# A change to a kernel

A Trainium2 kernel in Tile. Each change is traced through the code before it is run; then its result is given, and at the end why.

## The inputs

From the reference program:

~~~python
kernel_name = 'mk_gnn_resnorm_d1_gnn_r8_36cd62'
_drawn_inputs = setup_inputs
def setup_inputs(seed: int=0):
    np.random.seed(seed)
    _w = jnp.asarray
    def _rec_inputs():
        import jax
        import jax.numpy as jnp
        _gk = jax.random.key(seed)
        x = -0.000202 + 1 * jax.random.normal(jax.random.fold_in(_gk, 1), (12500, 128), jnp.float32)
        _s = jax.random.randint(jax.random.fold_in(_gk, 2), (100000,), 0, 12500, jnp.int32)
        _d = jax.random.randint(jax.random.fold_in(_gk, 3), (100000,), 0, 12500, jnp.int32)
        _loop = jnp.arange(12500, dtype=jnp.int32)
        src = jnp.concatenate([_s, _d, _loop])
        dst = jnp.concatenate([_d, _s, _loop])
        _o = jnp.argsort(dst, stable=True)
        src = src[_o]
        dst = dst[_o]
        edge_attr_128 = -4.21973e-05 + 0.999841 * jax.random.normal(jax.random.fold_in(_gk, 11), (212500, 128), jnp.float32)
        return (x, src, dst, edge_attr_128)
    x, src, dst, edge_attr_128 = _rec_inputs()
    def _L0_gnn_setup():
        import jax, jax.numpy as jnp
        import numpy as np
        NUM_HEADS = 8
        BN_EPS = 1e-05
        ATTN_EPS = 1e-06
        key = jax.random.key(seed)
        N, E, D = (6250, 75000, 128)
        ks = jax.random.split(key, 7)
        s = 1.0 / np.sqrt(D).astype(np.float32)
        return {'x': jax.random.normal(ks[0], (N, D), jnp.float32), 'edge_attr': jax.random.normal(ks[1], (E, D), jnp.float32), 'WQ': jax.random.normal(ks[2], (D, D), jnp.float32) * s, 'WK': jax.random.normal(ks[3], (D, D), jnp.float32) * s, 'WV': jax.random.normal(ks[4], (D, D), jnp.float32) * s, 'WE': jax.random.normal(ks[5], (D, D), jnp.float32) * s, 'bn_gamma': jnp.ones((D,), jnp.float32), 'bn_beta': jnp.zeros((D,), jnp.float32), 'edge_index': jax.random.randint(ks[6], (2, E), 0, N, dtype=jnp.int32)}
    _L0_gnn_all = _L0_gnn_setup()
    _L0_gnn_in = {k: v for k, v in _L0_gnn_all.items() if k in ('WQ', 'WK', 'WV', 'WE', 'bn_gamma', 'bn_beta')}
    del _L0_gnn_all
    return {'x': x, 'src': src, 'dst': dst, 'edge_attr_128': edge_attr_128, 'L0_gnn_WQ': _L0_gnn_in['WQ'], 'L0_gnn_WK': _L0_gnn_in['WK'], 'L0_gnn_WV': _L0_gnn_in['WV'], 'L0_gnn_WE': _L0_gnn_in['WE'], 'L0_gnn_bn_gamma': _L0_gnn_in['bn_gamma'], 'L0_gnn_bn_beta': _L0_gnn_in['bn_beta']}
def setup_inputs(seed=0):
    import zlib
    import numpy as np
    out = dict(_drawn_inputs(seed))
    spreads = {'L0_gnn_bn_gamma': (1.0, 0.2), 'L0_gnn_bn_beta': (0.0, 0.1)}
    factors = {}
    for name, (base, spread) in spreads.items():
        noise = np.random.default_rng([zlib.crc32(name.encode()), seed]).standard_normal(out[name].shape)
        drawn = base * np.exp(spread * noise) if base else spread * noise
        out[name] = jnp.asarray(drawn.astype(out[name].dtype))
    for name, factor in factors.items():
        out[name] = (out[name] * factor).astype(out[name].dtype)
    return out
~~~

## The kernel

This version passes the check below.

~~~python
from contextlib import ExitStack
import concourse.bass as bass
import concourse.tile as tile
from concourse import mybir
from concourse.bass import ds
from concourse._compat import with_exitstack
F32 = mybir.dt.float32
BF16 = mybir.dt.bfloat16
U8 = mybir.dt.uint8
I32 = mybir.dt.int32
AF = mybir.ActivationFunctionType
OP = mybir.AluOpType
AX = mybir.AxisListType
ET = mybir.EngineType
P = 128
H = 8
DH = 16
W = P + H
G = 8
U = 4
WN = 64
CH = 512
NSLOT = 8
NX = 8
EARLY = 4
RUN = 64
FIRST_ROW = 8
ROW_LAG = 3
ROW_STREAMS = (("SP", 16),)
RQ = 4
LAST = [3, 2]
def plan(N, T):
    n, r = divmod(T - sum(LAST), U)
    sizes = [U] * n + [r] * (r > 0) + list(LAST)
    assert n > 1 and len(sizes) % 2 == 0
    starts = [sum(sizes[:g]) for g in range(len(sizes))]
    cuts = list(range(0, N - 64, CH)) + [N - 64, N]
    due = {}
    thr = [0.0] * len(sizes)
    for j, c in enumerate(cuts[1:]):
        need = (c + (64 if c < N - CH else 24)) * T
        g = next((g for g, t in enumerate(starts) if t * N >= need), None)
        if g is not None:
            due.setdefault(g, []).append(j)
            thr[g] = float(c)
    return sizes, starts, cuts, due, thr
def row_plan(sizes):
    full = sizes.count(U) // 2
    used, plan_ = set(), []
    for _, n in ROW_STREAMS:
        groups, end = [], 0
        while True:
            end += P
            g = FIRST_ROW + -(-end // n) - 1 + ROW_LAG
            while g in used:
                g += 1
            if g >= full:
                break
            used.add(g)
            groups.append(g)
        plan_.append(groups)
    return plan_
def row_table(sp, sizes, starts):
    import numpy as np
    out = []
    for (_, n), groups in zip(ROW_STREAMS, row_plan(sizes)):
        ids = np.concatenate([sp[:, starts[2 * g] + G - 1] for g in groups])
        blocks = -(-len(ids) // (P * n))
        pad = np.zeros((blocks * P * n,), np.int32)
        pad[:len(ids)] = ids
        out.append(pad.reshape(blocks, P, n).transpose(1, 0, 2).reshape(P, blocks * n))
    return np.ascontiguousarray(np.concatenate(out, axis=1))
@with_exitstack
def gnn_kernel(
    ctx: ExitStack,
    tc: tile.TileContext,
    x: bass.AP,
    xT: bass.AP,
    src: bass.AP,
    rsrc: bass.AP,
    dst: bass.AP,
    dstb: bass.AP,
    eaT: bass.AP,
    wq: bass.AP,
    wk: bass.AP,
    wv: bass.AP,
    we: bass.AP,
    gamma: bass.AP,
    beta: bass.AP,
    thr: bass.AP,
    out: bass.AP,
    slow_only: bool = False,
):
    nc = tc.nc
    N, D = out.shape
    T = src.shape[1]
    NW = dstb.shape[1]
    usizes, ustarts, cuts, due, _ = plan(N, T)
    NG = NW // 2
    sizes = [usizes[2 * g] + usizes[2 * g + 1] for g in range(NG)]
    starts = [ustarts[2 * g] for g in range(NG)]
    NCH = len(cuts) - 1
    assert D == P and NW == len(usizes)
    ctx.enter_context(tc.manual_schedule())
    consts = ctx.enter_context(tc.tile_pool(name="consts", bufs=1))
    dram = ctx.enter_context(tc.tile_pool(name="dram", bufs=1, space=bass.MemoryType.DRAM))
    rows = ctx.enter_context(tc.tile_pool(name="rows", bufs=1))
    lps = ExitStack()
    pps = ExitStack()
    psp = pps.enter_context(tc.tile_pool(name="psum", bufs=1, space=bass.MemoryType.PSUM))
    wp = lps.enter_context(tc.tile_pool(name="work", bufs=2))
    tps = ExitStack()
    tab = tps.enter_context(tc.tile_pool(name="table", bufs=1))
    late = []
    kvd = dram.tile([N, 2 * P], F32, name="kvd")
    relT = dram.tile([T, P], BF16, name="relT")
    small_ps = psp.tile([P, 4, P], F32, name="ps_m", bufs=1)
    sum_ps = psp.tile([P, 4 * P], F32, name="ps_a", bufs=1)
    iota_ps, spare_ps = small_ps[:, 2, :], sum_ps[:, W:W + P]
    def exp_ps(g):
        c = (g % 2) * G * H
        return small_ps[:, 3, c:c + G * H].rearrange("p (t h) -> p t h", h=H)
    nxg = min(NX, sum(k == G for k in sizes))
    srcs = consts.tile([P, T], I32, name="srcs")
    nc.scalar.dma_start(srcs[:, :nxg * G], src[:, :nxg * G])
    w_kv = consts.tile([P, 2 * P], F32, name="w_kv")
    nc.sync.dma_start(w_kv[:, :P], wk)
    nc.sync.dma_start(w_kv[:, P:], wv)
    hx = consts.tile([P, N + P], F32, name="hx")
    cut = RUN * U
    loaded = [0]
    def load_xT(upto):
        while loaded[0] < min(upto, N):
            c = loaded[0]
            n = min(512 if c < 1024 else 1024, N - c)
            nc.sync.dma_start(hx[:, c:c + n], xT[:, c:c + n])
            loaded[0] += n
    load_xT(1024)
    base_i = consts.tile([P, NW], I32, name="base_i")
    rel_i = consts.tile([P, T], I32, name="rel_i")
    rel = rel_i.bitcast(F32)
    w_q = consts.tile([P, P], F32, name="w_q")
    w_e = consts.tile([P, P], F32, name="w_e")
    gb = consts.tile([P, 2], F32, name="gb")
    def load_rest():
        nc.scalar.dma_start(base_i, bass.AP(tensor=dstb.tensor, offset=dstb.offset, ap=[[0, P], [1, NW]]))
        nc.scalar.dma_start(rel_i[:, :cut], dst[:, :cut])
        nc.scalar.dma_start(row_ids, rsrc)
        nc.scalar.dma_start(w_q, wq)
        nc.scalar.dma_start(w_e, we)
        nc.scalar.dma_start(srcs[:, nxg * G:cut], src[:, nxg * G:cut])
    def load_last():
        nc.scalar.dma_start(rel_i[:, cut:], dst[:, cut:])
        nc.scalar.dma_start(srcs[:, cut:], src[:, cut:])
        nc.scalar.dma_start(gb[:, 0:1], gamma)
        nc.scalar.dma_start(gb[:, 1:2], beta)
    io_i = wp.tile([P, 4, P], I32, name="xt", bufs=2)[:, 0, :]
    nc.gpsimd.iota(io_i, pattern=[[1, P]], base=0, channel_multiplier=0)
    pi_i = consts.tile([P, 1], I32, name="pi_i")
    nc.gpsimd.iota(pi_i, pattern=[[0, 1]], base=0, channel_multiplier=1)
    nc.vector.tensor_copy(iota_ps, io_i)
    piota = consts.tile([P, 1], F32, name="piota")
    nc.vector.tensor_copy(piota, pi_i)
    ident = consts.tile([P, P], F32, name="ident")
    nc.vector.tensor_scalar(ident, iota_ps, piota, None, op0=OP.is_equal)
    wiota = consts.tile([P, 1], F32, name="wiota")
    nc.vector.tensor_copy(wiota[:WN], piota[:WN])
    nc.vector.tensor_scalar(wiota[WN:], piota[WN:], float(-WN), None, op0=OP.add)
    cent = consts.tile([P, P], F32, name="cent")
    nc.vector.tensor_scalar(cent, ident, -1.0 / P, None, op0=OP.add)
    ones = consts.tile([P, 1], F32, name="ones")
    nc.vector.memset(ones, 1.0)
    ones_row = consts.tile([1, P], F32, name="ones_row")
    nc.vector.memset(ones_row, 1.0)
    eps = consts.tile([P, 1], F32, name="eps")
    nc.vector.memset(eps, 1e-5)
    nc.vector.memset(hx[:, N:], 0.0)
    stats = consts.tile([P, NCH, 6], F32, name="stats")
    KV, XG, SLOT, PAIR = {}, {}, {}, {}
    free = list(range(NSLOT))
    pending = list(range(nxg, NG))
    table = [False]
    steady = [False]
    def slot(i):
        return rows.tile([P, 2 * G * P], F32, name=f"slot{i}")
    def kv_view(g, t):
        SLOT[g] = t[0]
        v = t[1].rearrange("p (g d) -> p g d", d=2 * P)
        KV[g] = lambda a, b, c, n=P: (v[:, a:b, c:c + n] if g not in by_row or b < G else
                                      by_row[g][:, :, c:c + n])
    def gather(out, table, e):
        return nc.gpsimd.indirect_dma_start(out=out, out_offset=None, in_=table,
                                            in_offset=bass.IndirectOffsetOnAxis(ap=srcs[:, e:e + 1], axis=0))
    queued = []
    def issue(n=0):
        while len(queued) > n:
            f, *a = queued.pop(0)
            f(*a)
    def pace(step):
        if queued:
            f, *a = queued.pop(0)
            tc.add_manual_dep(f(*a).ins, step.ins.name,
                              mybir.DependencyInfo(mybir.DependencyClass.Sync, mybir.DependencyReason.DATA),
                              reason="pace")
    by_row, fill = {}, {}
    cols = 0
    for (_, n), groups in zip(ROW_STREAMS, row_plan(usizes)):
        tot = len(groups) * P
        for q in range(-(-tot // n)):
            at = (q % P, cols + q // P * n, min(n, tot - q * n))
            fill.setdefault(FIRST_ROW + q, []).append(at + (groups, q * n))
        cols += -(-tot // (P * n)) * n
        by_row.update({g: None for g in groups})
    row_ids = consts.tile([P, cols], I32, name="row_ids")
    kvb = kvd.bitcast(U8).rearrange("n d -> (n d)")
    def parts(g, a, b):
        return [(a, b - 1), (b - 1, b)] if g in by_row and b == G else [(a, b)]
    def fetch_rows(g):
        for p, c, n, groups, at in fill.get(g, []):
            _, offs = nc.values_load_multi_w_load_instructions(
                row_ids[p:p + 1, c:c + n], engines=(ET.SP,), min_val=0, max_val=(N - 1) * 8 * P,
                skip_runtime_bounds_check_because="node ids")
            for r, off in enumerate(offs, at):
                k = groups[r // P]
                if r % P == 0:
                    by_row[k] = late[0].tile([P, 1, 2 * P], F32, name="byrow", bufs=2)
                nc.sync.dma_start(by_row[k][r % P:r % P + 1, 0, :].bitcast(U8), kvb[ds(off, 8 * P)].unsqueeze(0))
    def load_kv():
        while free and pending and table[0]:
            g = pending.pop(0)
            i = free.pop(0)
            kv_view(g, (i, slot(i)))
            for j in range(sizes[g] - (g in by_row)):
                queued.append((gather, KV[g](j, j + 1, 0, 2 * P).rearrange("p a d -> p (a d)"), kvd,
                               starts[g] + j))
            if not steady[0]:
                issue()
    for g in range(nxg):
        if g % 2 == 0:
            PAIR[g // 2] = free.pop(0)
            t = slot(PAIR[g // 2])
        XG[g] = t[:, (g % 2) * G * P:(g % 2 + 1) * G * P].rearrange("p (g d) -> p g d", d=P)
        for j in range(G):
            queued.append((gather, XG[g][:, j, :], x, g * G + j))
    for _ in range(11):
        f, *a = queued.pop(0)
        f(*a)
    turn = [0]
    def evac(o, i, act=None):
        turn[0] += 1
        if act or (act is None and turn[0] % 2):
            return nc.scalar.activation(o, i, AF.Copy)
        return nc.vector.tensor_copy(o, i)
    def wide():
        t = psp.tile([P, 4, P], F32, name=("ps_e", "ps_q")[turn[0] % 2], bufs=2)
        return t.rearrange("p (a b) d -> p a (b d)", b=2)
    def turned():
        return psp.tile([P, 4, P], F32, name="ps_t", bufs=2)
    XT = {}
    def turn_x(g, a, act=None):
        XT[g, a] = wp.tile([P, 4, P], F32, name="xt", bufs=2)
        ps = turned()
        for j in range(4):
            nc.tensor.transpose(ps[:, j, :], XG[g][:, a + j, :], ident)
        evac(XT[g, a], ps, act)
    def project(g, a, ps_kv, act=None):
        for c in (0, 2):
            ps = ps_kv()
            for j in (0, 1):
                nc.tensor.matmul(ps[:, j, :], XT[g, a][:, c + j, :], w_kv, start=True, stop=True)
            evac(KV[g](a + c, a + c + 2, 0, 2 * P), ps, act)
        if a and (g % 2 or g == nxg - 1):
            free.append(PAIR[g // 2])
            load_kv()
    def within(f, g):
        return f(g) if 0 <= g < NG else None
    runs = []
    for w, k in enumerate(usizes):
        if runs and runs[-1][2] == k and runs[-1][1] - runs[-1][0] < RUN:
            runs[-1][1] = w + 1
        else:
            runs.append([w, w + 1, k])
    def vw(a, r):
        return a[:, ustarts[r[0]]:ustarts[r[0]] + (r[1] - r[0]) * r[2]].rearrange("p (g k) -> p g k", k=r[2])
    def bc(a, r):
        return a[:, r[0]:r[1], None].to_broadcast([P, r[1] - r[0], r[2]])
    base_f = consts.tile([P, NW], F32, name="base_f")
    lim = consts.tile([P, NW], F32, name="lim")
    keep = consts.tile([P, NG], F32, name="keep")
    carry = consts.tile([P, NG], F32, name="carry")
    def locate():
        nc.vector.tensor_copy(base_f, base_i)
        nc.vector.tensor_sub(lim[:, :NW - 1], base_f[:, 1:], base_f[:, :NW - 1])
        nc.vector.memset(lim[:, NW - 1:], float(P))
        of = lim.rearrange("p (g h) -> p g h", h=2)
        for h in (0, 1):
            r = slice(h * WN, (h + 1) * WN)
            nc.vector.tensor_scalar(keep[r], of[r, :, h], wiota[r], None, op0=OP.is_gt)
            nc.vector.tensor_scalar(carry[r], of[r, :, h], wiota[r], None, op0=OP.is_equal)
        nc.vector.tensor_scalar(lim, lim, WN - 0.5, None, op0=OP.min)
    def place(r):
        nc.vector.tensor_copy(vw(rel, r), vw(rel_i, r))
        nc.vector.tensor_tensor(vw(rel, r), vw(rel, r), bc(base_f, r), op=OP.subtract)
        end = ustarts[r[0]] + (r[1] - r[0]) * r[2]
        for t in range(ustarts[r[0]], end, P):
            n = min(P, end - t)
            ps = spare_ps
            nc.tensor.transpose(ps[:n], rel[:, t:t + n], ident)
            row = wp.tile([P, P], BF16, name="relrow", bufs=2)
            nc.vector.tensor_copy(row[:n], ps[:n])
            nc.scalar.dma_start(relT[t:t + n, :], row[:n])
    RB = {}
    def load_quad(q):
        t = late[0].tile([P, RQ, U * P], BF16, name="rbq", bufs=2)
        for h in (0, 1):
            at = ustarts[2 * RQ * q + h] * P
            nc.sync.dma_start(t[h * WN:(h + 1) * WN], bass.AP(
                tensor=relT.tensor, offset=relT.offset + at, ap=[[0, WN], [G * P, RQ], [1, U * P]]))
        for k in range(RQ):
            RB[RQ * q + k] = t[:, k, :]
    quads = range(-(-2 * FIRST_ROW // RQ), sizes.count(G) // RQ)
    def load_rel(g):
        if g // RQ in quads:
            return
        RB[g] = wp.tile([P, U * P], BF16, name="rb", bufs=3)
        for h in (0, 1):
            t, n = ustarts[2 * g + h], usizes[2 * g + h]
            nc.sync.dma_start(RB[g][h * WN:(h + 1) * WN, :n * P],
                              bass.AP(tensor=relT.tensor, offset=relT.offset + t * P, ap=[[0, WN], [1, n * P]]))
    mv = consts.tile([P, 2], F32, name="mv")
    ab = consts.tile([P, 2], F32, name="ab")
    def norm_factors():
        nc.vector.bn_aggr(mv, stats)
        nc.scalar.activation(ab[:, 0:1], mv[:, 1:2], AF.Sqrt, bias=eps)
        nc.vector.reciprocal(ab[:, 0:1], ab[:, 0:1])
        nc.vector.tensor_mul(ab[:, 0:1], ab[:, 0:1], gb[:, 0:1])
        nc.vector.tensor_mul(ab[:, 1:2], ab[:, 0:1], mv[:, 0:1])
        nc.vector.tensor_sub(ab[:, 1:2], gb[:, 1:2], ab[:, 1:2])
    warm = consts.tile([P, 1], F32, name="warm")
    bad = consts.tile([P, len(runs) + 1], F32, name="bad")
    bad_i = consts.tile([1, 1], I32, name="bad_i")
    def check(i):
        if i < len(runs):
            tmp = wp.tile([P, 4, P], F32, name="xt", bufs=2).rearrange("p a b -> p (a b)")[:, :RUN * U] \
                .rearrange("p (g k) -> p g k", k=U)
            r = runs[i]
            v = tmp[:, :r[1] - r[0], :r[2]]
            nc.vector.tensor_tensor(v, vw(rel, r), bc(lim, r), op=OP.is_gt)
            nc.vector.scalar_tensor_tensor(v, vw(rel, r), 0.0, v, op0=OP.is_lt, op1=OP.add,
                                           accum_out=bad[:, i:i + 1])
        elif i == len(runs):
            t, thr_s = (wp.tile([P, 4, P], F32, name="xt", bufs=2).rearrange("p a b -> p (a b)")[0:1, :NW]
                        for _ in range(2))
            assert NW <= 4 * P
            nc.sync.dma_start(thr_s, thr)
            nc.vector.memset(bad[:, i:], 0.0)
            nc.vector.tensor_tensor(t, base_f[0:1, :], thr_s, op=OP.is_lt)
            nc.vector.tensor_reduce(bad[0:1, i:], t, axis=AX.X, op=OP.add)
        elif i == len(runs) + 1:
            t = wp.tile([P, 1], F32, name="bad1", bufs=1)
            nc.vector.tensor_reduce(t, bad, axis=AX.X, op=OP.add)
            if slow_only:
                nc.vector.memset(t, 1.0)
            ps = spare_ps
            nc.tensor.matmul(ps[0:1, 0:1], t, ones, start=True, stop=True)
            nc.vector.tensor_copy(bad_i, ps[0:1, 0:1])
    B4 = 4 * P
    NY = -(-N // B4)
    XR = {}
    todo = list(range(NY))
    def width(i):
        return min(B4, N - i * B4)
    def load_x():
        t = slot(free.pop(0))
        for k in range(4):
            if todo:
                i = todo.pop(0)
                XR[i] = t[:, k * B4:(k + 1) * B4]
                nc.sync.dma_start(XR[i][:, :width(i)], xT[:, i * B4:i * B4 + width(i)])
    EA, OH, OT, Q3, XW, BASE, MSG, QE, OS, AT, AGG, WT, PW = ({} for _ in range(13))
    def nt(g):
        return sizes[g]
    def halves(g):
        return [(0, usizes[2 * g]), (usizes[2 * g], nt(g))]
    def load(g):
        n = nt(g)
        EA[g] = wp.tile([P, G, P], F32, name="ea", bufs=3)
        nc.sync.dma_start(EA[g][:, :n, :].rearrange("p a b -> p (a b)"),
                          eaT[:, starts[g] * P:(starts[g] + n) * P])
    def project_main(g):
        half = [tab.tile([P, 4, 2 * P], F32, name="t", bufs=4) for _ in range(2)]
        KV[g] = lambda a, b, c, n=P: half[a // 4][:, a % 4:a % 4 + b - a, c:c + n]
        turn_x(g, 0, True)
        turn_x(g, 4, True)
        yield
        for a in (0, 4):
            project(g, a, lambda: turned().rearrange("p (a b) d -> p a (b d)", b=2), True)
            yield
    def q_window(g):
        _, BASE[g] = nc.values_load_multi_w_load_instructions(
            base_i[0:1, 2 * g:2 * g + 2], engines=(ET.Activation,), min_val=0, max_val=N,
            skip_runtime_bounds_check_because="node ids")
        XW[g] = wp.tile([P, P], F32, name="xw", bufs=8)
        for h in (0, 1):
            nc.scalar.activation(XW[g][:, h * WN:(h + 1) * WN], hx[:, ds(BASE[g][h], WN)], AF.Copy)
    def onehot(g):
        n, m = usizes[2 * g], usizes[2 * g + 1]
        t = wp.tile([P, U * P + U * WN], F32, name="oh", bufs=2)
        one = t[:, :n * P].rearrange("p (a b) -> p a b", b=P)
        two = t[:, U * P:U * P + m * WN].rearrange("p (a b) -> p a b", b=WN)
        OH[g] = [one[:, j, :] for j in range(n)] + [two[:, j, :] for j in range(m)]
        r = rel[:, starts[g]:starts[g] + nt(g)]
        nc.vector.tensor_tensor(one, iota_ps[:, None, :].to_broadcast([P, n, P]),
                                r[:, :n, None].to_broadcast([P, n, P]), op=OP.is_equal)
        nc.vector.tensor_scalar(one[:, :, WN], r[:, :n], lim[:, 2 * g:2 * g + 1], None, op0=OP.is_equal)
        nc.vector.tensor_tensor(two, iota_ps[:, None, :WN].to_broadcast([P, m, WN]),
                                r[:, n:, None].to_broadcast([P, m, WN]), op=OP.is_equal)
    def turned_onehot(g):
        OT[g] = wp.tile([P, U * P], BF16, name="ot", bufs=2)
        if usizes[2 * g] == usizes[2 * g + 1] == U:
            nc.vector.tensor_scalar(OT[g], RB[g], wiota, None, op0=OP.is_equal)
        else:
            for h in (0, 1):
                r, m = slice(h * WN, (h + 1) * WN), usizes[2 * g + h] * P
                nc.vector.tensor_scalar(OT[g][r, :m], RB[g][r, :m], wiota[r], None, op0=OP.is_equal)
    PQ, QR = {}, {}
    def q_mm(g):
        PQ[g] = small_ps[:, 0, :]
        return nc.tensor.matmul(PQ[g], XW[g], w_q, start=True, stop=True)
    def q_hi(g):
        Q3[g] = wp.tile([P, 3, P], BF16, name="q3", bufs=2)
        nc.scalar.activation(Q3[g][:, 0, :], PQ[g], AF.Copy, scale=0.25)
    def q_mid(g):
        QR[g] = wp.tile([P, P], F32, name="qr", bufs=1)
        nc.vector.scalar_tensor_tensor(QR[g], PQ[g], 0.25, Q3[g][:, 0, :], op0=OP.mult, op1=OP.subtract)
        nc.scalar.activation(Q3[g][:, 1, :], QR[g], AF.Copy)
    def q_lo(g):
        nc.vector.tensor_sub(Q3[g][:, 2, :], QR[g], Q3[g][:, 1, :])
    def ehqe(g):
        QE[g], WT[g] = [], []
        for a, b in halves(g):
            eh = psp.tile([P, U * P], F32, name="ps_e", bufs=2)[:, :(b - a) * P]
            nc.tensor.matmul(eh, w_e, EA[g][:, a:b, :].rearrange("p a b -> p (a b)"), start=True, stop=True)
            t = wp.tile([P, U * P], F32, name="wt", bufs=2)
            nc.scalar.activation(t[:, :(b - a) * P], eh, AF.Copy)
            WT[g].append(t)
            QE[g].append(psp.tile([P, U * P], F32, name="ps_q", bufs=2)[:, :(b - a) * P])
        for k in range(3):
            for h, (a, b) in enumerate(halves(g)):
                r = slice(h * WN, (h + 1) * WN)
                nc.tensor.matmul(QE[g][h], Q3[g][r, k, :], OT[g][r, :(b - a) * P], start=(k == 0), stop=(k == 2))
    def both(g, h):
        a, b = halves(g)[h]
        t = WT[g][h][:, :(b - a) * P]
        nc.vector.tensor_tensor(t, t, QE[g][h], op=OP.mult)
    def turn_back(g):
        PW[g] = []
        for h, (a, b) in enumerate(halves(g)):
            ps = turned()
            for j in range(b - a):
                nc.tensor.transpose(ps[:, j, :], WT[g][h][:, j * P:(j + 1) * P], ident)
            PW[g].append(ps)
    PR, SS, RZ = {}, {}, {}
    def products(g):
        PR[g] = wp.tile([P, G, P], F32, name="p", bufs=1)
        for i, (a, b) in enumerate(halves(g)):
            for c, d in parts(g, a, b):
                nc.vector.tensor_tensor(PR[g][:, c:d, :], KV[g](c, d, 0), PW[g][i][:, c - a:d - a, :], op=OP.mult)
    def scores(g):
        n = nt(g)
        SS[g] = wp.tile([P, G, H], F32, name="s", bufs=1)
        nc.vector.tensor_reduce(SS[g][:, :n, :], PR[g][:, :n, :].rearrange("p t (h d) -> p t h d", d=DH),
                                axis=AX.X, op=OP.add)
    def clip_exp(g):
        n = nt(g)
        nc.vector.tensor_scalar(SS[g][:, :n, :], SS[g][:, :n, :], 5.0, -5.0, op0=OP.min, op1=OP.max)
        MSG[g] = wp.tile([P, G, W], F32, name="msg", bufs=2)
        nc.scalar.activation(exp_ps(g)[:, :n, :], SS[g][:, :n, :], AF.Exp)
        nc.scalar.activation(MSG[g][:, :n, P:], SS[g][:, :n, :], AF.Exp)
    def message(g):
        for a, b in (halves(g) if g < nxg and g not in SLOT else parts(g, 0, sizes[g])):
            nc.vector.tensor_tensor(
                MSG[g][:, a:b, :P].rearrange("p t (h d) -> p t h d", d=DH),
                KV[g](a, b, P).rearrange("p t (h d) -> p t h d", d=DH),
                exp_ps(g)[:, a:b, :, None].to_broadcast([P, b - a, H, DH]), op=OP.mult)
        if g in SLOT:
            free.append(SLOT[g])
            load_kv()
    def gather_sum(g):
        AGG[g] = sum_ps[:, :W]
        n = usizes[2 * g]
        for j in [*range(n - 1), *range(n, nt(g)), n - 1]:
            if g and j == n - 1:
                nc.tensor.matmul(AGG[g][0:1, :], carry[WN:, g - 1:g], OS[g - 1][WN:], start=False, stop=False)
            nc.tensor.matmul(AGG[g][WN if j >= n else 0:], OH[g][j], MSG[g][:, j, :], start=(j == 0),
                             stop=(j == n - 1))
    def sums_out(g):
        OS[g] = wp.tile([P, W], F32, name="os", bufs=2)
        nc.scalar.activation(OS[g], AGG[g], AF.Copy)
    def denom(g):
        RZ[g] = wp.tile([P, H], F32, name="rz", bufs=2)
        nc.vector.tensor_scalar(RZ[g], OS[g][:, P:], 1e-6, None, op0=OP.add)
    def recip(g):
        nc.vector.reciprocal(RZ[g], RZ[g])
    def attn(g):
        AT[g] = wp.tile([P, P], F32, name="at", bufs=1)
        nc.vector.scalar_tensor_tensor(
            AT[g].rearrange("p (h d) -> p h d", d=DH), OS[g][:, :P].rearrange("p (h d) -> p h d", d=DH),
            keep[:, g:g + 1], RZ[g][:, :, None].to_broadcast([P, H, DH]), op0=OP.mult, op1=OP.mult)
    NEW = {}
    def add_x(g):
        NEW[g] = ps = (psp.tile([P, 4, P], F32, name="ps_t", bufs=2)[:, 0, :] if NG - 3 <= g < NG - 1 else
                       small_ps[:, 1, :])
        nc.tensor.matmul(ps, AT[g], ident, start=True, stop=False)
        return nc.tensor.matmul(ps, ident, XW[g], start=False, stop=True)
    def x_out(g):
        for h in (0, 1):
            nc.scalar.activation(hx[:, ds(BASE[g][h], WN)], NEW[g][:, h * WN:(h + 1) * WN], AF.Copy)
    def bn_part(j):
        nc.vector.bn_stats(stats[:, j, :], hx[:, cuts[j]:cuts[j + 1]])
    NB = -(-N // P)
    def table_rows(b):
        t = tab.tile([P, 4, 2 * P], F32, name="t", bufs=4)
        for q in range(b, min(b + 4, NB), 2):
            ps = wide()
            m = min(2, NB - q)
            for i in range(m):
                n = min(P, N - (q + i) * P)
                nc.tensor.matmul(ps[:n, i, :], hx[:, (q + i) * P:(q + i) * P + n], w_kv, start=True, stop=True)
            fl = min(m, N // P - q)
            if fl:
                step = evac(t[:, q - b:q - b + fl, :], ps[:, :fl, :])
            if fl < m:
                nc.vector.tensor_copy(t[:n, q - b + fl, :], ps[:n, fl, :])
        full = min(4, N // P - b)
        if full > 0:
            nc.sync.dma_start(kvd[b * P:(b + full) * P, :].rearrange("(c p) d -> p c d", p=P), t[:, :full, :])
        if b + 4 > N // P and N % P:
            r0 = N // P * P
            nc.sync.dma_start(kvd[r0:N, :], t[:N - r0, N // P - b, :])
        while len(queued) > max(0, nxg * G - 11 - 11 * (b // 4 + 1) // 5):
            pace(step)
    NQ = -(-NB // 4)
    early = min(EARLY, nxg)
    piece = {}
    for k in range(2 * early):
        piece.setdefault(3 + k * (NQ - 4) // (2 * early), []).append((k // 2, 4 * (k % 2)))
    def both_halves(g):
        both(g, 0)
        both(g, 1)
    steps = [[(locate,)], [(place, runs[0])], [(q_window, 0), (q_window, 1)], [(q_mm, 0), (q_hi, 0)],
             [(q_mid, 0), (load_rel, 0)], [(q_lo, 0), (load, 0)], [(q_mm, 1), (q_hi, 1), (load_rel, 1)],
             [(q_mid, 1), (q_window, 2)], [(q_lo, 1), (load_rel, 2)], [(load, 1)], [(turned_onehot, 0)],
             [(turned_onehot, 1)], [], [(ehqe, 0), (both_halves, 0)], [(turn_back, 0), (q_mm, 2), (q_hi, 2)],
             [(q_mid, 2)]]
    first_step = NQ - len(steps) - 1
    assert first_step > 3 and max(piece) < first_step + 14
    for q in range(NQ):
        load_xT((q + 5) * 4 * P)
        if q == 2:
            load_rest()
        for g, a in piece.get(q, []):
            if a == 0:
                i = free.pop(0)
                kv_view(g, (i, slot(i)))
            turn_x(g, a)
        table_rows(4 * q)
        for g, a in piece.get(q, []):
            project(g, a, wide)
        k = q - first_step
        if 0 <= k < len(steps):
            for f, *a in steps[k]:
                f(*a)
    while queued:
        f, *a = queued.pop(0)
        f(*a)
    table[0] = True
    load_kv()
    ehqe(1)
    onehot(0)
    within(load, 2)
    turned_onehot(2)
    load_rel(3)
    q_window(3)
    load_rel(4)
    load(3)
    done = set()
    first_check, every = NG // 8, max(1, NG // (2 * len(runs) + 4))
    assert first_check + every * (len(runs) + 1) < NG
    steady[0] = True
    def bn_parts(a, b):
        for w in range(a, b):
            for j in due.get(w, []):
                bn_part(j)
                done.add(j)
    AHEAD = [0, 1, 2, 3, 4, 5, 6, 12, 18]
    RING = ["ps_e", "ps_e", "ps_q", "ps_q", "ps_t", "ps_t", "ps_a", "ps_m"]
    def blocks(i):
        n = width(i)
        return [(k, min(P, n - k * P)) for k in range(-(-n // P))]
    def part_of_x(i, ps):
        for k, m in blocks(i):
            nc.tensor.matmul(ps[:m, k, :], XR[i][:, k * P:k * P + m], cent, start=(k == 0), stop=False)
    PX = {}
    def ahead(i):
        if i in AHEAD:
            r = RING[i % len(RING)]
            PX[i] = psp.tile([P, 4, P], F32, name=r, bufs=RING.count(r))
            part_of_x(i, PX[i])
    for g in range(NG):
        within(load, g + 4)
        within(load_rel, g + 5)
        if (g + 6) % RQ == 0 and (g + 6) // RQ in quads:
            load_quad((g + 6) // RQ)
        fetch_rows(g)
        within(products, g)
        if g == NG - 1:
            ahead(2)
            ahead(3)
        within(both_halves, g + 1)
        step = within(add_x, g - 3)
        step = within(q_mm, g + 3) or step
        if step is not None and queued:
            pace(step)
        issue()
        within(gather_sum, g - 1)
        if g + 1 < nxg and g + 1 not in SLOT:
            for _ in project_main(g + 1):
                pass
        if g == NG - 2:
            ahead(0)
            ahead(1)
        within(turn_back, g + 1)
        within(scores, g)
        within(clip_exp, g)
        within(q_hi, g + 3)
        within(x_out, g - 3)
        within(sums_out, g - 1)
        within(q_lo, g + 2)
        within(denom, g - 2)
        within(recip, g - 2)
        within(attn, g - 2)
        within(q_window, g + 4)
        within(turned_onehot, g + 3)
        within(ehqe, g + 2)
        within(q_mid, g + 3)
        if g == NG - 1:
            add_x(g - 2)
        within(message, g)
        within(onehot, g + 1)
        if g == 2:
            load_last()
        for r in runs[1:]:
            if g == max(4, r[0] // 2 - 12):
                place(r)
        if g >= first_check and (g - first_check) % every == 0:
            check((g - first_check) // every)
        while free and todo and not pending:
            load_x()
        if g == NG - 2:
            flag = [nc.values_load(bad_i[0:1, 0:1], min_val=0, max_val=1 << 20,
                                   skip_runtime_bounds_check_because="a count")]
        bn_parts(2 * g - 5, 2 * g - 3)
        if g == 4:
            nc.vector.tensor_scalar(row_ids, row_ids, 8 * P, None, op0=OP.mult)
        if g == FIRST_ROW - 1:
            tps.close()
            late.append(tps.enter_context(tc.tile_pool(name="late", bufs=1)))
    last = NG - 1
    nc.scalar.activation(warm, eps, AF.Sqrt)
    gather_sum(last)
    x_out(last - 2)
    denom(last - 1)
    recip(last - 1)
    attn(last - 1)
    add_x(last - 1)
    sums_out(last)
    x_out(last - 1)
    denom(last)
    recip(last)
    attn(last)
    bn_parts(2 * last - 3, 2 * last + 1)
    add_x(last)
    for i in (4, 5, 6):
        ahead(i)
    x_out(last)
    for j in range(NCH):
        if j not in done:
            bn_part(j)
    norm_factors()
    tps.close()
    lps.close()
    pairs = [[i] for i in range(min(2, NY))] + [list(range(i, min(i + 2, NY))) for i in range(2, NY - 1, 2)]
    if pairs[-1][-1] < NY - 1:
        pairs.append([NY - 1])
    if len(pairs[-1]) > 1 and width(NY - 1) < B4:
        pairs[-1:] = [[NY - 2], [NY - 1]]
    on_vector = {i for i in range(8, NY, 2) if width(i) == B4 and i not in AHEAD}
    by_reduce = {0, 2} | {i for i in range(3, NY, 2) if width(i) == B4}
    def last_stage(fin, bank, PX):
        Y, PY, V = {}, {}, {}
        pick = fin.tile([P, P], BF16, name="pick", bufs=1)
        nc.gpsimd.memset(pick, 0.0)
        for r in (0, 32, 64):
            nc.gpsimd.memset(pick[r:r + 1], 1.0)
        shift = fin.tile([P, P], BF16, name="shift", bufs=1)
        scaled_cent = fin.tile([P, P], F32, name="scaled_cent", bufs=1)
        def residual(i):
            c, n = i * B4, width(i)
            if i in AHEAD:
                return
            Y[i] = fin.tile([P, B4], F32, name="y", bufs=8)
            y, h = Y[i][:, :n], hx[:, c:c + n]
            if i in on_vector:
                nc.vector.scalar_tensor_tensor(y, h, ab[:, 0:1], XR[i][:, :n], op0=OP.mult, op1=OP.add)
            else:
                nc.gpsimd.tensor_scalar(y, h, ab[:, 0:1], ab[:, 1:2], op0=OP.mult, op1=OP.add)
                nc.gpsimd.tensor_tensor(y, y, XR[i][:, :n], op=OP.add)
        def split_shift():
            ps = bank(7)[:65, 0, :]
            nc.tensor.matmul(ps, ab[:, 1:2].to_broadcast([P, 65]), cent, start=True, stop=True)
            rest = fin.tile([P, P], F32, name="rest", bufs=1)
            mid = fin.tile([P, P], BF16, name="mid", bufs=1)
            nc.scalar.activation(shift[:65], ps, AF.Copy)
            nc.vector.tensor_sub(rest[:65], ps, shift[:65])
            nc.scalar.activation(mid[:65], rest[:65], AF.Copy)
            nc.scalar.activation(shift[32:33], mid[32:33], AF.Copy)
            nc.vector.tensor_sub(shift[64:65], rest[64:65], mid[64:65])
        def centred(i):
            PY[i] = ps = PX[i] if i in PX else bank(i)
            c, full = i * B4, i in AHEAD
            if i == 0:
                split_shift()
            if full:
                if i not in PX:
                    part_of_x(i, ps)
                for k, m in blocks(i):
                    nc.tensor.matmul(ps[:m, k, :], hx[:, c + k * P:c + k * P + m], scaled_cent, start=False,
                                     stop=False)
            if i < 2:
                nc.tensor.matmul(ps, ab[:, 1:2].to_broadcast([P, P]), cent[:, None, :].to_broadcast([P, 4, P]),
                                 start=False, stop=True)
            elif full or i in on_vector:
                nc.tensor.matmul(ps, pick[:65], shift[:65, None, :].to_broadcast([65, 4, P]), start=not full,
                                 stop=full)
            if not full:
                whole = i in on_vector
                for k, m in blocks(i):
                    nc.tensor.matmul(ps[:m, k, :], Y[i][:, k * P:k * P + m], cent, start=not whole,
                                     stop=(k == 3 or not whole))
        def spread(p):
            nb = len(blocks(p[-1]))
            return V[p[0]][:, :len(p), :nb, 0]
        def variance(p):
            v = fin.tile([P, 2, 4, 1], F32, name="v", bufs=4)
            V[p[0]] = v
            if blocks(p[-1])[-1][1] < P:
                nc.vector.memset(v, 1.0)
            for h, i in sorted(enumerate(p), key=lambda e: e[1] not in by_reduce):
                if i in by_reduce:
                    sq4 = fin.tile([P, 4, P], F32, name="sq4", bufs=2)
                    nc.scalar.activation(sq4, PY[i], AF.Square, scale=P ** -0.5)
                    nc.vector.tensor_reduce(v[:, h, :, 0], sq4, axis=AX.X, op=OP.add)
                else:
                    sq = fin.tile([P, P], F32, name="sq")
                    for k, m in blocks(i):
                        nc.scalar.activation(sq[:m], PY[i][:m, k, :], AF.Square, scale=P ** -0.5,
                                             accum_out=v[:m, h, k, :])
            nc.scalar.activation(spread(p), spread(p), AF.Sqrt, bias=eps)
        def scaled(p):
            v = V[p[0]]
            nc.vector.reciprocal(spread(p), spread(p))
            o = fin.tile([P, 2, 4, P], F32, name="o")
            for h, i in enumerate(p):
                bl = blocks(i)
                c, fb = i * B4, sum(m == P for _, m in bl)
                if fb:
                    nc.vector.tensor_tensor(o[:, h, :fb, :], PY[i][:, :fb, :],
                                            v[:, h, :fb, :].to_broadcast([P, fb, P]), op=OP.mult)
                    nc.sync.dma_start(out[c:c + fb * P, :].rearrange("(c p) d -> p c d", p=P), o[:, h, :fb, :])
                for k, m in bl[fb:]:
                    nc.vector.tensor_scalar(o[:m, h, k, :], PY[i][:m, k, :], v[:m, h, k, :], None, op0=OP.mult)
                    nc.sync.dma_start(out[c + k * P:c + k * P + m, :], o[:m, h, k, :])
        nc.vector.tensor_scalar(scaled_cent, cent, ab[:, 0:1], None, op0=OP.mult)
        for i in range(len(pairs) + 5):
            for f, k in ((residual, i), (centred, i - 2), (variance, i - 2), (scaled, i - 3)):
                if 0 <= k < len(pairs):
                    if f in (residual, centred):
                        for c in pairs[k]:
                            f(c)
                    else:
                        f(pairs[k])
    with tc.tile_pool(name="fin", bufs=3) as fin:
        last_stage(fin, lambda i: psp.tile([P, 4, P], F32, name=RING[i % 8], bufs=RING.count(RING[i % 8])), PX)
    pps.close()
    with tc.If(flag[0] != 0):
        any_order(tc, N, T, hx, xT, src, dst, eaT, w_q, w_e, kvd, dram, ident, stats, cuts)
        norm_factors()
        with tc.tile_pool(name="fin", bufs=3) as fin, \
                tc.tile_pool(name="fps", bufs=8, space=bass.MemoryType.PSUM) as fps:
            last_stage(fin, lambda i: fps.tile([P, 4, P], F32, name="ps_y", bufs=8), {})
def any_order(tc, N, T, hx, xT, src, dst, eaT, w_q, w_e, kvd, dram, ident, stats, cuts):
    nc = tc.nc
    NB = -(-N // P)
    qd = dram.tile([NB * P + P, P], F32, name="qd")
    acc = dram.tile([NB * P + P, W], F32, name="acc")
    with tc.tile_pool(name="ao", bufs=1) as ap, \
            tc.tile_pool(name="ao_ps", bufs=1, space=bass.MemoryType.PSUM) as pp:
        nc.sync.dma_start(hx[:, :N], xT)
        zero = ap.tile([P, W], F32, name="zero")
        nc.vector.memset(zero, 0.0)
        for b in range(NB + 1):
            nc.sync.dma_start(acc[b * P:(b + 1) * P, :], zero)
            qs = ap.tile([P, P], F32, name="qs", bufs=2)
            if b < NB:
                n = min(P, N + P - b * P)
                ps = pp.tile([P, P], F32, name="ps_q", bufs=2)
                nc.tensor.matmul(ps[:n], hx[:, b * P:b * P + n], w_q, start=True, stop=True)
                nc.vector.tensor_copy(qs[:n], ps[:n])
            else:
                nc.vector.memset(qs, 0.0)
            nc.sync.dma_start(qd[b * P:(b + 1) * P, :], qs)
        si = ap.tile([P, 1], I32, name="si")
        di = ap.tile([P, 1], I32, name="di")
        df = ap.tile([P, 1], F32, name="df")
        ea = ap.tile([P, P], F32, name="ea1")
        kv = ap.tile([P, 2 * P], F32, name="kv1")
        qe = ap.tile([P, P], F32, name="qe1")
        ac = ap.tile([P, W], F32, name="ac1")
        sel = ap.tile([P, P], F32, name="sel")
        s = ap.tile([P, H], F32, name="s1")
        msg = ap.tile([P, W], F32, name="msg1")
        with tc.For_i(0, T) as t:
            nc.sync.dma_start(si, src[:, ds(t, 1)])
            nc.sync.dma_start(di, dst[:, ds(t, 1)])
            nc.sync.dma_start(ea, eaT[:, ds(t * P, P)])
            nc.gpsimd.indirect_dma_start(out=kv, out_offset=None, in_=kvd,
                                         in_offset=bass.IndirectOffsetOnAxis(ap=si[:, :1], axis=0))
            nc.gpsimd.indirect_dma_start(out=qe, out_offset=None, in_=qd,
                                         in_offset=bass.IndirectOffsetOnAxis(ap=di[:, :1], axis=0))
            nc.gpsimd.indirect_dma_start(out=ac, out_offset=None, in_=acc,
                                         in_offset=bass.IndirectOffsetOnAxis(ap=di[:, :1], axis=0))
            nc.vector.tensor_copy(df, di)
            dt = pp.tile([P, P], F32, name="ps_d")
            nc.tensor.transpose(dt, df.to_broadcast([P, P]), ident)
            nc.vector.tensor_scalar(sel, dt, df, None, op0=OP.is_equal)
            eh = pp.tile([P, P], F32, name="ps_e1")
            nc.tensor.matmul(eh, ea, w_e, start=True, stop=True)
            nc.vector.scalar_tensor_tensor(qe, qe, 0.25, kv[:, :P], op0=OP.mult, op1=OP.mult)
            nc.vector.tensor_tensor(qe, qe, eh, op=OP.mult)
            nc.vector.tensor_reduce(s, qe.rearrange("p (h d) -> p h d", d=DH), axis=AX.X, op=OP.add)
            nc.vector.tensor_scalar(s, s, 5.0, -5.0, op0=OP.min, op1=OP.max)
            nc.scalar.activation(msg[:, P:], s, AF.Exp)
            nc.vector.tensor_tensor(
                msg[:, :P].rearrange("p (h d) -> p h d", d=DH), kv[:, P:].rearrange("p (h d) -> p h d", d=DH),
                msg[:, P:, None].to_broadcast([P, H, DH]), op=OP.mult)
            sm = pp.tile([P, W], F32, name="ps_s")
            nc.tensor.matmul(sm, sel, msg, start=True, stop=True)
            nc.vector.tensor_add(ac, ac, sm)
            nc.gpsimd.indirect_dma_start(out=acc, out_offset=bass.IndirectOffsetOnAxis(ap=di[:, :1], axis=0),
                                         in_=ac, in_offset=None)
        for b in range(NB):
            n = min(P, N - b * P)
            a = ap.tile([P, W], F32, name="a", bufs=2)
            nc.sync.dma_start(a, acc[b * P:(b + 1) * P, :])
            r = ap.tile([P, H], F32, name="r", bufs=2)
            nc.vector.tensor_scalar(r, a[:, P:], 1e-6, None, op0=OP.add)
            nc.vector.reciprocal(r, r)
            at = ap.tile([P, P], F32, name="at1", bufs=2)
            nc.vector.tensor_tensor(
                at.rearrange("p (h d) -> p h d", d=DH), a[:, :P].rearrange("p (h d) -> p h d", d=DH),
                r[:, :, None].to_broadcast([P, H, DH]), op=OP.mult)
            ps = pp.tile([P, P], F32, name="ps_q", bufs=2)
            nc.tensor.transpose(ps, at, ident)
            nc.vector.tensor_add(hx[:, b * P:b * P + n], hx[:, b * P:b * P + n], ps[:, :n])
        for j in range(len(cuts) - 1):
            nc.vector.bn_stats(stats[:, j, :], hx[:, cuts[j]:cuts[j + 1]])
def lay_out(x, src, dst, edge_attr_128, L0_gnn_WQ, L0_gnn_WK, L0_gnn_WV, L0_gnn_WE, L0_gnn_bn_gamma,
            L0_gnn_bn_beta):
    import numpy as np
    x, src, dst, ea = (np.asarray(a) for a in (x, src, dst, edge_attr_128))
    N, E = x.shape[0], src.shape[0]
    T = -(-E // P)
    sizes, starts, _, _, thr = plan(N, T)
    def tiles(a, fill):
        p = np.full((T * P,), fill, np.int32)
        p[:E] = a
        return np.ascontiguousarray(p.reshape(T, P).T)
    sp = tiles(src, 0)
    eaT = np.zeros((P, T * P), np.float32)
    eaT[:, :E] = ea.T
    return {
        "x": np.ascontiguousarray(x),
        "xT": np.ascontiguousarray(x.T),
        "src": sp,
        "rsrc": row_table(sp, sizes, starts),
        "dst": tiles(dst, N),
        "dstb": np.ascontiguousarray(dst[None, [t * P for t in starts]]),
        "eaT": eaT,
        "wq": np.asarray(L0_gnn_WQ), "wk": np.asarray(L0_gnn_WK),
        "wv": np.asarray(L0_gnn_WV), "we": np.asarray(L0_gnn_WE),
        "gamma": np.asarray(L0_gnn_bn_gamma).reshape(P, 1),
        "beta": np.asarray(L0_gnn_bn_beta).reshape(P, 1),
        "thr": np.asarray([thr], np.float32),
    }
def kernel(**inputs):
    import numpy as np
    import concourse.bacc as bacc
    from concourse.bass_utils import run_bass_kernel_spmd
    N = np.asarray(inputs["x"]).shape[0]
    arrays = lay_out(**inputs)
    nc = bacc.Bacc("TRN2", target_bir_lowering=False, num_devices=1)
    args = [nc.dram_tensor(k, a.shape, mybir.dt.from_np(a.dtype), kind="ExternalInput").ap()
            for k, a in arrays.items()]
    args.append(nc.dram_tensor("out", (N, P), F32, kind="ExternalOutput").ap())
    with tile.TileContext(nc) as tc:
        gnn_kernel(tc, *args)
    r = run_bass_kernel_spmd(nc, [arrays], core_ids=[0])
    return r.results[0]["out"]
~~~

## The check

Each version is built for the chip and then run in the instruction-level simulator with its race detector on. The run must end, and the outputs must be finite and agree with the reference within bounds. A version can fail by a data race, a semaphore race, a deadlock, NaN or inf, wrong values, a read of memory that it has not written, or a refusal by the build. The simulator fills memory that was never written with NaN and refuses most reads of bytes that still belong to an earlier tile. Tile gives a tile its slot at its first write; tiles of one tag take their slots in the order in which the code first writes them, while other ready work may be reordered; a deadlock over slots is found when the kernel is built. The race detector takes semaphore waits and drains, with what follows from them, as order. Queue order serves between TensorE's matmuls and transposes, except in the row-tile case below; on another engine it does not order a compute instruction's write after an earlier compute instruction's read, whatever the distance. It also counts as data races, when nothing orders them, two engines on one PSUM bank and 32-partition quadrant, reads included; two matmuls from different row tiles of one tiling mode into one bank and quadrant; and two Pool instructions in which different Q7 cores both read or both write the same 16 partitions, the cores being counted from each operand's start partition. A wait on an engine's compute instruction covers its earlier compute instructions. Most reads of SBUF or PSUM bytes last written under another tensor's name are refused, padding included.

## Change 1, to the kernel above

~~~diff
--- before.py
+++ after.py
@@ -24,6 +24,7 @@
 NX = 8
 EARLY = 4
 RUN = 64
+ROWS = P
 FIRST_ROW = 8
 ROW_LAG = 3
 ROW_STREAMS = (("SP", 16),)
@@ -60,16 +61,8 @@
             groups.append(g)
         plan_.append(groups)
     return plan_
-def row_table(sp, sizes, starts):
-    import numpy as np
-    out = []
-    for (_, n), groups in zip(ROW_STREAMS, row_plan(sizes)):
-        ids = np.concatenate([sp[:, starts[2 * g] + G - 1] for g in groups])
-        blocks = -(-len(ids) // (P * n))
-        pad = np.zeros((blocks * P * n,), np.int32)
-        pad[:len(ids)] = ids
-        out.append(pad.reshape(blocks, P, n).transpose(1, 0, 2).reshape(P, blocks * n))
-    return np.ascontiguousarray(np.concatenate(out, axis=1))
+def row_groups(sizes):
+    return [2 * g for groups in row_plan(sizes) for g in groups]
 @with_exitstack
 def gnn_kernel(
     ctx: ExitStack,
@@ -145,7 +138,9 @@
     def load_rest():
         nc.scalar.dma_start(base_i, bass.AP(tensor=dstb.tensor, offset=dstb.offset, ap=[[0, P], [1, NW]]))
         nc.scalar.dma_start(rel_i[:, :cut], dst[:, :cut])
-        nc.scalar.dma_start(row_ids, rsrc)
+        for q, m, c, n, at in row_loads:
+            nc.scalar.dma_start(row_ids[q % P:q % P + m, c:c + n], bass.AP(
+                tensor=rsrc.tensor, offset=rsrc.offset + at, ap=[[n, m], [1, n]]))
         nc.scalar.dma_start(w_q, wq)
         nc.scalar.dma_start(w_e, we)
         nc.scalar.dma_start(srcs[:, nxg * G:cut], src[:, nxg * G:cut])
@@ -203,15 +198,23 @@
                               mybir.DependencyInfo(mybir.DependencyClass.Sync, mybir.DependencyReason.DATA),
                               reason="pace")
     by_row, fill = {}, {}
-    cols = 0
+    row_loads = []
+    cols = ids = 0
     for (_, n), groups in zip(ROW_STREAMS, row_plan(usizes)):
         tot = len(groups) * P
         for q in range(-(-tot // n)):
             at = (q % P, cols + q // P * n, min(n, tot - q * n))
             fill.setdefault(FIRST_ROW + q, []).append(at + (groups, q * n))
+        for q in range(0, tot // n, P):
+            row_loads.append((q, min(P, tot // n - q), cols + q // P * n, n, ids + q * n))
+        if tot % n:
+            q = tot // n
+            row_loads.append((q, 1, cols + q // P * n, tot % n, ids + q * n))
         cols += -(-tot // (P * n)) * n
+        ids += tot
         by_row.update({g: None for g in groups})
     row_ids = consts.tile([P, cols], I32, name="row_ids")
+    nc.vector.memset(row_ids, 0)
     kvb = kvd.bitcast(U8).rearrange("n d -> (n d)")
     def parts(g, a, b):
         return [(a, b - 1), (b - 1, b)] if g in by_row and b == G else [(a, b)]
@@ -887,13 +890,14 @@
         p[:E] = a
         return np.ascontiguousarray(p.reshape(T, P).T)
     sp = tiles(src, 0)
+    rsrc = [sp[:, starts[g] + G - 1].reshape(P // ROWS, ROWS) for g in row_groups(sizes)]
     eaT = np.zeros((P, T * P), np.float32)
     eaT[:, :E] = ea.T
     return {
         "x": np.ascontiguousarray(x),
         "xT": np.ascontiguousarray(x.T),
         "src": sp,
-        "rsrc": row_table(sp, sizes, starts),
+        "rsrc": np.ascontiguousarray(np.concatenate(rsrc, axis=1)),
         "dst": tiles(dst, N),
         "dstb": np.ascontiguousarray(dst[None, [t * P for t in starts]]),
         "eaT": eaT,
~~~

### Trace

1. The hunks, in order.
- `ROWS = P`: new constant 128, used only in `lay_out`.
- `row_table` is removed; `row_groups` returns `2 * g` for each group of `row_plan`. Host side only.
- `load_rest`: the single DMA `row_ids <- rsrc` becomes a loop over `row_loads` on the scalar queue, with a hand-built DRAM access pattern `[[n, m], [1, n]]`.
- The plan loop builds `row_loads` and `ids`; `fill`, `cols` and `by_row` are unchanged. A new `nc.vector.memset(row_ids, 0)` follows the tile.
- `lay_out`: `rsrc` becomes a concatenation of `[P // ROWS, ROWS]` pieces along axis 1.

2. The numbers. N = 12500, E = 212500, T = ceil(212500/128) = 1661 (1660·128 = 212480). In `plan`, divmod(1656, 4) = (414, 0), so sizes = 414 fours + [3, 2], 416 entries, NG = 208. In `row_plan`, full = 207 and n = 16. For the k-th group (k from 1), end = 128k and g = 8 + 8k − 1 + 3 = 10 + 8k: 18, 26, …; k = 24 gives 202 < 207, k = 25 gives 210 and breaks. That makes 24 groups and tot = 3072. Then tot // 16 = 192, tot % 16 = 0, and cols = ceil(3072/2048)·16 = 32. `row_ids` is [128, 32] int32.

3. Host layout. Does `rsrc` hold the same ids in the same order? The old code took `sp[:, starts[2 * g] + G - 1]` per group. The new code takes `sp[:, starts[g] + G - 1]` with g already doubled by `row_groups`, and `starts` in `lay_out` is the unit-level list from `plan`, the same one passed to `row_table`. First group: starts[36] + 7 = 151; last: starts[404] + 7 = 1623 < 1661. Each piece is reshaped to (1, 128) and 24 pieces along axis 1 give (1, 3072) int32. Flat element 128k + r is row r of the k-th group, which is the old `ids` before padding.

4. `row_loads` by hand. `range(0, 192, 128)` gives q = 0 and 128.
- q = 0: (0, 128, 0, 16, 0). Destination `row_ids[0:128, 0:16]`, source offset 0, pattern [[16,128],[1,16]], elements 0..2047.
- q = 128: (128, min(128, 64) = 64, 0 + 1·16 = 16, 16, 2048). Destination `row_ids[0:64, 16:32]`, since 128 % 128 = 0; source elements 2048..3071.
`cols` and `ids` are both still 0 at these lines, since their increments come after. The `tot % n` branch is skipped. The last element read is 2048 + 63·16 + 15 = 3071, the last of the tensor, so nothing is out of bounds.

5. Do the positions match those that `fetch_rows` reads? `fill` entry q has partition `q % P`, column `q // P * 16`, count 16, and row number `q * n`. q = 0: partition 0, columns 0:16, expects ids 0..15; the first load puts 0..15 there. q = 127: partition 127, ids 2032..2047; first load, 127·16 = 2032. q = 128: partition 0, columns 16:32, ids 2048..2063; second load, first row. q = 191: partition 63, columns 16:32, ids 3056..3071; 2048 + 63·16 = 3056. This agrees with the old `pad.reshape(blocks, P, n).transpose(1, 0, 2)`, where element [p, b·16 + j] is ids[b·2048 + p·16 + j]. The keys run from 8 to 199, all below NG = 208.

6. Unwritten bytes. The two loads leave `row_ids[64:128, 16:32]` untouched; the old host padding gave zeros there. Is that corner read? At g == 4, `nc.vector.tensor_scalar(row_ids, row_ids, 8 * P, None, op0=OP.mult)` reads the whole tile. `nc.vector.memset(row_ids, 0)` writes all 128 × 32 elements under the same name first, so the corner holds 0, as before. The values stay at most 12499·1024, a number below 2^14 times a power of two, exact in fp32.

7. Order of the memset and the loads. Could the memset land after the DMAs and zero the ids? In trace order the memset stands at the definition of `row_ids`; `load_rest()` is called later, at `if q == 2:` in the table loop. The closure reads `row_loads` and `row_ids` at call time, when both exist. Both writes go to one pool tile, so Tile records write-after-write from the memset to each DMA and makes the scalar queue wait for VectorE before issuing. `tc.manual_schedule()` is not described among the printed lines; the code holds no explicit semaphores for any cross-engine access, so the waits come from tile access history. The same history orders the g == 4 multiply after both DMAs' completion, and `values_load_multi_w_load_instructions` at g ≥ 8 after the multiply.

8. Do the two loads conflict with each other? They write columns 0:16 and 16:32, disjoint byte ranges. The Trainium skill page "DMA: Bandwidth & Descriptors" warns that two DMAs on one queue are not ordered, and that an element named twice in one destination is unsafe. Neither applies: the destinations are disjoint plain slices, with partitions in dim 0, and each element is named once.

9. Neighbours and deadlock. On VectorE the memset comes after `nc.vector.memset(hx[:, N:], 0.0)` and before the first `evac` copies. It has no inputs, and `row_ids` has its own tag in `consts` with one tile, so it waits for no release. The new wait on the scalar queue in `load_rest` points to a VectorE instruction traced earlier, whose predecessors depend only on the two iotas and the `xt` slot's first use. No cycle forms. The removed DMA carried only the dependency into the multiply, which both new DMAs now carry.

10. Legality. The DMAs are int32 to int32 with no cast, issued from ACT, with a contiguous last dim of 64 bytes; the slowest dims, 128 and 64, match on both sides. The small descriptors here cost time only. The source pattern is on the DRAM side, so the partition-step rule does not concern it. The memset writes an SBUF int32 tile from partition 0 with value 0, a 4-byte element at an aligned start. SBUF use is the same [128, 32] tile; only the moment of its first write moves earlier, while `consts` is already open. `rsrc` appears nowhere else in the kernel, so its new shape (1, 3072) meets no other assumption.

11. Weighing. Every `row_ids` element read by `fetch_rows` holds the value it held before, the loads stay inside `rsrc`, and the ordering follows from tile dependencies. The riskiest new access is the whole-tile read at g == 4 over `row_ids[64:128, 16:32]`, which no DMA writes any more; `nc.vector.memset(row_ids, 0)` closes it. The remaining doubt is a builder objection to the memset on int32 or to the hand-built pattern, and no printed line suggests one. The forecast is a pass.

Verdict before the run: it passes the check (chance of passing: 92 in 100).

### Result

The version passed the check. It also gave the right result on a Trainium2 chip.

## Why change 1 passed

A near version read memory that it had not written, or went out of bounds:

~~~text
RuntimeError: Attempt to read data for sbuf tensor row_ids_113 (id: 24) accessed memory that's partially uninitialized
~~~

From that version to this one:

~~~diff
--- before.py
+++ after.py
@@ -215,4 +215,5 @@
         by_row.update({g: None for g in groups})
     row_ids = consts.tile([P, cols], I32, name="row_ids")
+    nc.vector.memset(row_ids, 0)
     kvb = kvd.bitcast(U8).rearrange("n d -> (n d)")
     def parts(g, a, b):
~~~

The risk lies in the corner of `row_ids` that no DMA fills any more. With 24 groups there are 3072 ids, or 192 rows of 16, in a [128, 32] tile. The two `row_loads` write partitions 0:128 × columns 0:16 and partitions 0:64 × columns 16:32. Partitions 64:128 × columns 16:32, 1024 elements, get nothing.

`fetch_rows` reads only filled rows, but `nc.vector.tensor_scalar(row_ids, row_ids, 8 * P, None, op0=OP.mult)` at `g == 4` reads the whole tile. In the original kernel `row_table` padded with `np.zeros`, and `dma_start(row_ids, rsrc)` wrote every element. The change removes both, and `nc.vector.memset(row_ids, 0)` takes over. It is traced before `load_rest()` runs, so the ids overwrite the zeros.

The deciding rule comes from the check and the message, not from a skill page: most reads of SBUF or PSUM are refused unless every byte read was last written under that tensor's name. The near version lacks only the memset and stopped on `row_ids_113` as "partially uninitialized". The message names the tensor but not the instruction. The multiply is the likely reader, being the only printed read that covers the corner. On a chip the near version would likely scale stale values that nothing uses (not run).

The trace in hindsight. The forecast was right. Step 6 decided it: it found the unfilled `row_ids[64:128, 16:32]`, the whole-tile multiply that reads it, and the memset that covers it, which is the line the near version lacks. Steps 3 to 5 showed the ids keep their positions. 

Step 7 inferred the wait from the memset to the loads from tile access history; the call `tc.manual_schedule()` is printed, but what it does is not. The pass under the race detector and the right result on the chip support that order. The build accepted the int32 memset and the hand-built source pattern, which settles the doubt left in step 11.

To carry over. When a host-padded, whole-tile load is replaced by loads of the real entries only, list the cells left unfilled and check each reader of the tile, whole-tile in-place operations included, for an earlier write under the same name.
